# Recommendation forward pass: embedding gather, three field-interaction layers, dense multilayer tower

A Trainium2 kernel in raw Bass, and a series of changes to it. Each change is traced through the code, then its result is given.

The batch of 512 runs in 16 chunks of 32. For each chunk gpsimd gathers embeddings, tensor transposes them, and sync, with scalar for part of chunk 0, stores them to DRAM; sync loads them back as rotated or broadcast tiles. `STEPS` interleaves three interaction layers: vector multiplies pairs of tiles, and tensor contracts the products with weights into the PSUM banks `z`. Products of kind "w" go to tensor whole, while kinds "v" and "g" are split into a high part by scalar and a low part by vector or gpsimd. Scalar applies the bias and ReLU, gpsimd folds the sums into `logits`, and three dense layers follow; counting semaphores order every slot and bank across the engines.

## The inputs

The reference program's inputs, by name, type and shape:

~~~text
dense_ctx: float32 [512, 16]
ids: int32 [512, 39]
tbl_0: float32 [125000, 16]
tbl_1: float32 [1250, 16]
tbl_2: float32 [12500, 16]
tbl_3: float32 [1000, 16]
tbl_4: float32 [1250, 16]
tbl_5: float32 [1250, 16]
tbl_6: float32 [1000, 16]
tbl_7: float32 [1000, 16]
tbl_8: float32 [12500, 16]
tbl_9: float32 [1000, 16]
tbl_10: float32 [12500, 16]
tbl_11: float32 [12500, 16]
tbl_12: float32 [125000, 16]
tbl_13: float32 [12500, 16]
tbl_14: float32 [1250, 16]
tbl_15: float32 [125000, 16]
tbl_16: float32 [12500, 16]
tbl_17: float32 [1000, 16]
tbl_18: float32 [12500, 16]
tbl_19: float32 [125000, 16]
tbl_20: float32 [1000, 16]
tbl_21: float32 [12500, 16]
tbl_22: float32 [12500, 16]
tbl_23: float32 [1250, 16]
tbl_24: float32 [125000, 16]
tbl_25: float32 [12500, 16]
tbl_26: float32 [1000, 16]
tbl_27: float32 [1000, 16]
tbl_28: float32 [12500, 16]
tbl_29: float32 [1250, 16]
tbl_30: float32 [1250, 16]
tbl_31: float32 [125000, 16]
tbl_32: float32 [1000, 16]
tbl_33: float32 [125000, 16]
tbl_34: float32 [12500, 16]
tbl_35: float32 [125000, 16]
tbl_36: float32 [1250, 16]
tbl_37: float32 [1000, 16]
tbl_38: float32 [125000, 16]
W_top1: float32 [272, 512]
b_top1: float32 [512]
W_top2: float32 [512, 256]
b_top2: float32 [256]
W_top3: float32 [256, 1]
L0_rec_w0: float32 [39, 39, 128]
L0_rec_w1: float32 [39, 64, 128]
L0_rec_w2: float32 [39, 64, 128]
L0_rec_b0: float32 [128]
L0_rec_b1: float32 [128]
L0_rec_b2: float32 [128]
~~~

## The kernel

This version passes the check below.

~~~python
import concourse.bass as bass
from concourse import mybir
from contextlib import ExitStack
BATCH, FIELDS, DIM = 512, 39, 16
PART = 128
OUT = 128
KEEP = OUT // 2
SUB = 32
N = DIM * SUB
CHUNKS = BATCH // SUB
BY = PART // SUB
GATHERS = -(-FIELDS // BY)
ROT = FIELDS // 2 + 1
ROT_PER_TILE = PART // FIELDS
T0 = -(-ROT // ROT_PER_TILE)
TURN = FIELDS + 1
ROWS0 = ROT_PER_TILE * TURN
LAST0 = (ROT - (T0 - 1) * ROT_PER_TILE) * TURN
T1 = -(-FIELDS // 2)
SKEW = 11
LAST = T1 - 1
TIMES = 5
LINES = TIMES * FIELDS
GT = 2
G0 = -(-T0 // GT)
G1 = T1 // GT
GROUPS = {0: G0, 1: G1, 2: G1}
KIND = {0: "vwww", 1: "vgwwvwgvww", 2: "gvwgvgwvww"}
TAKEN = {0: (1, 0, 2, 3), 1: (0, 1, 2, 3, 4, 5, 6, 8, 7, 9), 2: (2, 1, 0, 3, 4, 6, 5, 8, 7, 9)}
WHOLE_SLOTS = 4
RAW_SLOTS = 2
PART_SLOTS = {"v": 2, "g": 2}
LAG = 2
HALF_TILE_AT = 8
SECTION = 4
SECTIONS = T1 // SECTION
STORES = 2 * BY
FOLDS = 3
FIRST_ROWS, FIRST_KEPT = 11, 2
H1, H2, DENSE = 512, 256, 16
DENSE_AT = (0, 32, 64)
DENSE_ROWS = DENSE_AT[-1] + DENSE
def tiles_of(layer, g):
    return range(GT * g, min(T0 if layer == 0 else T1 - 1, GT * g + GT))
def groups_of(layer, kind):
    return [g for g in range(GROUPS[layer]) if KIND[layer][g] in kind]
def whole_tiles(layer):
    return [t for g in groups_of(layer, "w") for t in tiles_of(layer, g)]
def split_tiles(layer):
    return [t for g in groups_of(layer, "vg") for t in tiles_of(layer, g)]
def tower(nc, A, fields, out):
    fp32, fp32r, i32 = mybir.dt.float32, mybir.dt.float32r, mybir.dt.int32
    ALU, ACT = mybir.AluOpType, mybir.ActivationFunctionType
    RELU = ACT.Relu
    with ExitStack() as ctx:
        def sb(name, shape, dt=fp32):
            return ctx.enter_context(nc.sbuf_tensor(name, shape, dt))
        def bank(name):
            return ctx.enter_context(nc.psum_tensor(name, [PART, N], fp32))
        def sem(name):
            return ctx.enter_context(nc.semaphore(name))
        W = {n: len(whole_tiles(n)) for n in range(3)}
        P0, P1, P2 = (len(split_tiles(n)) for n in range(3))
        PARTS = P0 + P1 + P2 + 2
        w = [sb(f"w{n}", [PART, W[n], OUT]) for n in range(3)]
        w_high = sb("w_high", [PART, PARTS, OUT], fp32r)
        w_low = sb("w_low", [PART, PARTS, OUT], fp32r)
        wt3 = sb("wt3", [PART, H2 // PART])
        bias = sb("bias", [PART, 3])
        bt1 = sb("bt1", [PART, H1 // PART])
        bt2 = sb("bt2", [PART, H2 // PART])
        ident = sb("ident", [PART, PART])
        ids_all = sb("ids_all", [PART, CHUNKS, GATHERS], i32)
        base = sb("base", [PART, GATHERS], i32)
        rows_all = ids_all
        emb = [sb(f"emb{n}", [PART, GATHERS * DIM]) for n in range(2)]
        xt = sb("xt", [PART, 2, PART])
        rot = sb("rot", [PART, T0, N])
        rep = sb("rep", [ROWS0, N])
        bc = [sb(f"bc{n}", [PART, T1, N]) for n in range(2)]
        whole = sb("whole", [PART, WHOLE_SLOTS, GT, N])
        raw = sb("raw", [PART, RAW_SLOTS, GT, N])
        high = {k: sb(f"high_{k}", [PART, PART_SLOTS[k], GT, N], fp32r) for k in "vg"}
        low = {k: sb(f"low_{k}", [PART, PART_SLOTS[k], GT, N], fp32r) for k in "vg"}
        stack_raw = sb("stack_raw", [PART, N])
        stack = sb("stack", [PART, N], fp32r)
        direct01 = [sb(f"direct01_{n}", [PART, N]) for n in range(2)]
        direct2 = sb("direct2", [PART, N])
        halves = [sb(f"sum{n}", [PART, n * SUB]) for n in (8, 4, 2)]
        logits = sb("logits", [PART, 2, BATCH])
        dense = logits[:, :, :].rearrange("p a b -> p (a b)")[:, 0:BATCH // PART * DENSE_ROWS].rearrange("p (j r) -> p j r", r=DENSE_ROWS)
        dense_parts = sb("dense_parts", [DENSE_ROWS, BATCH], fp32r)
        rows = bc[1][:, :, :].rearrange("p a n -> p (a n)").rearrange("p (t s) -> p t s", s=OUT)
        to_split = rows[:, 0:PARTS, :]
        w0_rev = rows[:, PARTS:PARTS + T0, :]
        wt1 = bc[0][:, 0:2, :]
        wt1_dense = bc[0][0:DENSE_ROWS, 2, :].rearrange("p (a s) -> p a s", s=OUT)
        wt1_parts = w_high[0:DENSE_ROWS, 0:H1 // OUT, :]
        wt2 = bc[0][:, 3:5, :].rearrange("p a (b n) -> p (a b) n", n=H2)
        h1 = whole[:, 0:2].rearrange("p a b n -> p (a b) n")
        h2 = whole[:, 2]
        y = whole[0:1, 3, 0]
        z = [bank(f"z{n}") for n in range(3)]
        xk = [bank(f"xk{n}") for n in range(2)]
        left = bank("left")
        raw_bank = ctx.enter_context(nc.psum_tensor("raw_bank", [PART, GT, N], fp32))
        left0 = left[0:ROWS0, :]
        dense_bank = raw_bank[:, 0]
        h1_banks = (raw_bank[:, 0], left[:, :], raw_bank[:, 1], z[0][:, :])
        ids_in = sem("ids_in")
        w0_in = sem("w0_in")
        split_in = sem("split_in")
        w12_in = sem("w12_in")
        small_in = sem("small_in")
        small_top_in = sem("small_top_in")
        top_in = sem("top_in")
        ident_zero = sem("ident_zero")
        ident_ready = sem("ident_ready")
        w0_ready = sem("w0_ready")
        w_high_ready = sem("w_high_ready")
        w_low_ready = sem("w_low_ready")
        rows_ready = sem("rows_ready")
        gathered = [sem(f"gathered{n}") for n in range(2)]
        transposed = sem("transposed")
        xt_ready = sem("xt_ready")
        stored = sem("stored")
        rep_in = sem("rep_in")
        left_ready = sem("left_ready")
        rot_first = sem("rot_first")
        rot_rest = sem("rot_rest")
        bc_in = [[sem(f"bc_in{b}_{n}") for n in range(SECTIONS)] for b in range(2)]
        whole_ready = sem("whole_ready")
        whole_free = sem("whole_free")
        raw_ready = {k: sem(f"raw_ready_{k}") for k in "vg"}
        high_ready = {k: sem(f"high_ready_{k}") for k in "vg"}
        low_ready = {k: sem(f"low_ready_{k}") for k in "vg"}
        parts_free = {k: sem(f"parts_free_{k}") for k in "vg"}
        stack_ready = sem("stack_ready")
        stack_high = sem("stack_high")
        stack_low = sem("stack_low")
        stack_free = sem("stack_free")
        x_ready = [sem(f"x_ready{n}") for n in range(2)]
        d_ready = [sem(f"d_ready{n}") for n in range(3)]
        d_free01 = sem("d_free01")
        d_free2 = sem("d_free2")
        folded = sem("folded")
        dense_zero = sem("dense_zero")
        dense_in = sem("dense_in")
        dense_t = sem("dense_t")
        dense_high = sem("dense_high")
        top_high = sem("top_high")
        top_parts = sem("top_parts")
        dense_ready = sem("dense_ready")
        h1_done = sem("h1_done")
        h1_ready = sem("h1_ready")
        h2_done = sem("h2_done")
        h2_ready = sem("h2_ready")
        y_done = sem("y_done")
        y_ready = sem("y_ready")
        written = sem("written")
        block = ctx.enter_context(nc.Block())
        CHUNK_ROWS = LINES * N
        ROWS = (ROWS0, PART, PART)
        PHASES = range(1, CHUNKS)
        IN = range(CHUNKS)
        STEPS = [(0, 0), (1, 0), (0, 1), (2, 0), (0, 2), (1, 1)]
        STEPS += [(layer, p + 2 - layer) for p in PHASES for layer in range(3) if p + 2 - layer in IN]
        EACH = [(layer, c, g) for layer, c in STEPS for g in range(GROUPS[layer])]
        NO = {k: {x: n for n, x in enumerate(x for x in EACH if KIND[x[0]][x[2]] == k)} for k in "wvg"}
        WHOLE_NO = NO["w"]
        STACK_NO = {x: n for n, x in enumerate(x for x in STEPS if x[0])}
        FOLDED = [("01", 0), ("01", 1)]
        FOLDED += [x for p in range(1, CHUNKS + 1) for x in (("2", p - 1), ("01", p + 1)) if x[1] in IN]
        FOLD_NO = {x: n for n, x in enumerate(FOLDED)}
        PART_AT = {(layer, t): n for n, (layer, t) in enumerate((m, t) for m in range(3) for t in split_tiles(m))}
        WHOLE_AT = {(m, t): n for m in range(3) for n, t in enumerate(whole_tiles(m))}
        def wholes_to(layer, c):
            return max(WHOLE_NO[layer, c, h] for h in groups_of(layer, "w")) + 1
        def multiplied(engine, layer, c, g):
            for kind, ready in (("w", whole_ready), ("v", raw_ready["v"]), ("g", raw_ready["g"])):
                done = [NO[kind][layer, c, h] for h in groups_of(layer, kind) if h <= g]
                if done:
                    engine.wait_ge(ready, max(done) + 1)
        def turn_bank(c):
            return z[1] if c == 3 else z[2]
        def layer0_read(engine, c):
            multiplied(engine, 0, c, G0 - 1)
        def store_rows(queue, c, part):
            at, turns, again = c * CHUNK_ROWS, GATHERS * N, FIELDS * N
            first, width = (0, PART) if part == 0 else (PART // DIM, (GATHERS - PART // DIM) * DIM)
            for f in range(BY):
                if part and f == BY - 1:
                    width = (FIELDS - f * GATHERS - first) * DIM
                queue.dma_start(bass.AP(fields.tensor, at + f * turns + first * N, [[SUB, width], [again, TIMES], [1, SUB]]),
                                xt[0:width, part, None, f * SUB:(f + 1) * SUB].to_broadcast([width, TIMES, SUB])).then_inc(stored, 16)
        @block.sync
        def _(sp):
            sp.dma_start(ids_all[:, :, :], A["ids"]).then_inc(ids_in, 16)
            sp.dma_start(w[0][0:ROWS0, :, :], A["w0_whole"].rearrange("(t p) s -> p t s", p=ROWS0)).then_inc(w0_in, 16)
            sp.dma_start(to_split[0:ROWS0, 0:P0, :], A["w0_split"].rearrange("(t p) s -> p t s", p=ROWS0)).then_inc(w0_in, 16)
            sp.dma_start(w0_rev[0:ROWS0, :, :], A["w0_rev"].rearrange("(t p) s -> p t s", p=ROWS0)).then_inc(w0_in, 16)
            sp.dma_start(to_split[:, P0:PARTS, :], A["w12_split"].rearrange("(t p) s -> p t s", p=PART)).then_inc(split_in, 16)
            for layer in (1, 2):
                sp.dma_start(w[layer][:, :, :], A[f"w{layer}_whole"].rearrange("(t p) s -> p t s", p=PART)).then_inc(w12_in, 16)
            def store(c):
                sp.wait_ge(xt_ready, 2 * (c + 1))
                store_rows(sp, c, 0)
                if c:
                    store_rows(sp, c, 1)
                sp.wait_ge(stored, (c + 1) * 16 * STORES)
            def load_rotations(c):
                at = c * CHUNK_ROWS
                if c > 1:
                    sp.wait_ge(left_ready, c - 1)
                elif c:
                    layer0_read(sp, 0)
                for r in range(ROT_PER_TILE):
                    src = bass.AP(fields.tensor, at, [[N, TURN], [1, N]])
                    sp.dma_start(rep[r * TURN:(r + 1) * TURN, :], src).then_inc(rep_in, 16)
                if c > 1:
                    layer0_read(sp, c - 1)
                for first, last, arrived in ((0, GT, rot_first), (GT, T0, rot_rest)):
                    src = bass.AP(fields.tensor, at + first * ROT_PER_TILE * N, [[N, PART], [ROT_PER_TILE * N, last - first], [1, N]])
                    sp.dma_start(rot[:, first:last, :], src).then_inc(arrived, 16)
            def load_broadcasts(c, sections=range(SECTIONS)):
                at, b = c * CHUNK_ROWS, c % 2
                if c == 1:
                    sp.wait_ge(w0_ready, 2)
                    sp.wait_ge(w_high_ready, 2)
                    sp.wait_ge(w_low_ready, 2)
                for n in sections:
                    first, end = SECTION * n, min(LAST, SECTION * (n + 1))
                    if c >= 2:
                        multiplied(sp, 2, c - 2, (end - 1) // GT)
                    src = bass.AP(fields.tensor, at + (SKEW * first % FIELDS) * N, [[N, PART], [SKEW * N, end - first], [1, N]])
                    sp.dma_start(bc[b][:, first:end, :], src).then_inc(bc_in[b][n], 16)
                if SECTIONS - 1 not in sections:
                    return
                if c >= 2:
                    sp.wait_ge(stack_ready, STACK_NO[2, c - 2] + 1)
                for half in range(2):
                    src = bass.AP(fields.tensor, at + (SKEW * LAST % FIELDS) * N, [[N, KEEP], [1, N]])
                    sp.dma_start(bc[b][half * KEEP:(half + 1) * KEEP, LAST, :], src).then_inc(bc_in[b][SECTIONS - 1], 16)
            store(0)
            load_rotations(0)
            load_broadcasts(0, range(2))
            store(1)
            load_broadcasts(0, range(2, SECTIONS))
            load_rotations(1)
            load_broadcasts(1)
            store(2)
            load_rotations(2)
            for c in range(3, CHUNKS + 1):
                if c in IN:
                    store(c)
                    load_rotations(c)
                load_broadcasts(c - 1)
            multiplied(sp, 2, CHUNKS - 2, G1 - 1)
            sp.wait_ge(stack_ready, STACK_NO[2, CHUNKS - 2] + 1)
            sp.dma_start(wt1[:, :, :], A["W_top1"][0:2 * OUT, :].rearrange("(t p) n -> p t n", p=PART)).then_inc(top_in, 16)
            for row in DENSE_AT:
                sp.dma_start(wt1_dense[row:row + DENSE, :, :], A["W_top1"][2 * OUT:2 * OUT + DENSE, :].rearrange("p (a s) -> p a s", s=OUT)).then_inc(top_in, 16)
            sp.dma_start(wt2[:, :, :], A["W_top2"].rearrange("(t p) n -> p t n", p=PART)).then_inc(top_in, 16)
            sp.wait_ge(y_ready, 1)
            sp.dma_start(out.rearrange("(a b) c -> a (b c)", a=1), y).then_inc(written, 16)
            sp.wait_ge(written, 16)
        @block.gpsimd
        def _(pool):
            pool.memset(dense[:, :, :], 0.0).then_inc(dense_zero, 1)
            pool.memset(ident[:, :], 0.0).then_inc(ident_zero, 1)
            pool.wait_ge(ident_zero, 1)
            pool.affine_select(out=ident[:, :], in_=ident[:, :], compare_op=ALU.not_equal, fill=1.0,
                               base=0, pattern=[[-1, PART]], channel_multiplier=1).then_inc(ident_ready, 1)
            pool.wait_ge(ids_in, 32)
            pool.tensor_tensor(rows_all[:, :, :], ids_all[:, :, :], base[:, None, :].to_broadcast([PART, CHUNKS, GATHERS]), ALU.add).then_inc(rows_ready, 1)
            pool.wait_ge(rows_ready, 1)
            def gather(c, columns=range(GATHERS)):
                if c >= 2:
                    pool.wait_ge(transposed, c - 1)
                for j in columns:
                    pool.indirect_dma_start(emb[c % 2][:, j * DIM:(j + 1) * DIM], None, A["tables"],
                                            bass.IndirectOffsetOnAxis(rows_all[:, c, j:j + 1], 0)).then_inc(gathered[c % 2], 16)
            def stack_part(layer, c):
                pool.wait_ge(stack_high, STACK_NO[layer, c] + 1)
                pool.tensor_tensor(stack[0:KEEP, :], stack_raw[0:KEEP, :], stack[0:KEEP, :], ALU.subtract).then_inc(stack_low, 1)
            def low_part(layer, c, i):
                k, m = NO["g"][layer, c, groups_of(layer, "g")[i]], ROWS[layer]
                pool.wait_ge(high_ready["g"], k + 1)
                pool.tensor_tensor(low["g"][0:m, k % PART_SLOTS["g"]], raw[0:m, k % RAW_SLOTS], high["g"][0:m, k % PART_SLOTS["g"]], ALU.subtract).then_inc(low_ready["g"], 1)
            def sums(n, src, column, c, read, read_to):
                width = N // 2
                pool.tensor_tensor(halves[0][:, :], src[:, 0:width], src[:, width:2 * width], ALU.add).then_inc(read, 1)
                pool.wait_ge(read, read_to)
                pool.tensor_tensor(halves[1][:, :], halves[0][:, 0:width // 2], halves[0][:, width // 2:width], ALU.add).then_inc(folded, 1)
                pool.wait_ge(folded, n + 1)
                pool.tensor_tensor(halves[2][:, :], halves[1][:, 0:width // 4], halves[1][:, width // 4:width // 2], ALU.add).then_inc(folded, 1)
                pool.wait_ge(folded, n + 2)
                pool.tensor_tensor(logits[:, column, c * SUB:(c + 1) * SUB], halves[2][:, 0:SUB], halves[2][:, SUB:2 * SUB], ALU.add).then_inc(folded, 1)
            def fold01(c):
                pool.wait_ge(d_ready[0], c + 1)
                pool.wait_ge(d_ready[1], c + 1)
                sums(FOLDS * FOLD_NO["01", c], direct01[c % 2], 0, c, d_free01, c + 1)
            def fold2(c):
                pool.wait_ge(d_ready[2], c + 1)
                sums(FOLDS * FOLD_NO["2", c], direct2, 1, c, d_free2, c + 1)
            for c in range(3):
                gather(c)
            low_part(1, 0, 0)
            gather(3, range(0, 2))
            low_part(1, 0, 1)
            gather(3, range(2, 5))
            stack_part(1, 0)
            low_part(2, 0, 0)
            gather(3, range(5, 8))
            low_part(2, 0, 1)
            gather(3, range(8, GATHERS))
            low_part(2, 0, 2)
            fold01(0)
            stack_part(2, 0)
            gather(4, range(0, 3))
            low_part(1, 1, 0)
            gather(4, range(3, 6))
            low_part(1, 1, 1)
            gather(4, range(6, 8))
            stack_part(1, 1)
            gather(4, range(8, GATHERS))
            fold01(1)
            for p in range(1, CHUNKS + 1):
                more, third, second = p + 4 in IN, p + 1 in IN, p in IN
                if more:
                    gather(p + 4, range(0, 3))
                fold2(p - 1)
                if third:
                    low_part(1, p + 1, 0)
                if more:
                    gather(p + 4, range(3, 5))
                if third:
                    low_part(1, p + 1, 1)
                if more:
                    gather(p + 4, range(5, 6))
                if third:
                    stack_part(1, p + 1)
                if second:
                    low_part(2, p, 0)
                    low_part(2, p, 1)
                if more:
                    gather(p + 4, range(6, 9))
                if second:
                    low_part(2, p, 2)
                if more:
                    gather(p + 4, range(9, GATHERS))
                if third:
                    fold01(p + 1)
                if second:
                    stack_part(2, p)
        @block.scalar
        def _(act):
            act.dma_start(base[:, :], A["base"]).then_inc(ids_in, 16)
            for layer in range(3):
                act.dma_start(bias[:, layer:layer + 1], A[f"L0_rec_b{layer}"].rearrange("(s a) -> s a", a=1)).then_inc(small_in, 16)
            act.wait_ge(dense_zero, 1)
            for row in DENSE_AT:
                act.dma_start(dense[:, :, row:row + DENSE], A["dense_ctx"].rearrange("(j p) c -> p j c", p=PART)).then_inc(dense_in, 16)
            with nc.allow_non_contiguous_dma(reason="small columns"):
                act.dma_start(wt3[:, :], A["W_top3"].rearrange("(t p) n -> p (t n)", p=PART)).then_inc(small_top_in, 16)
                act.dma_start(bt1[:, :], A["b_top1"].rearrange("(t p) -> p t", p=PART)).then_inc(small_top_in, 16)
                act.dma_start(bt2[:, :], A["b_top2"].rearrange("(t p) -> p t", p=PART)).then_inc(small_top_in, 16)
            def turned(c):
                act.wait_ge(transposed, c + 1)
                if c:
                    act.wait_ge(stored, c * 16 * STORES)
                rest = GATHERS * DIM - PART
                turn = turn_bank(c)
                act.activation(xt[:, 0, :], turn[:, 0:PART], ACT.Copy).then_inc(xt_ready, 1)
                act.activation(xt[0:rest, 1, :], turn[0:rest, PART:2 * PART], ACT.Copy).then_inc(xt_ready, 1)
            def left_factor(c):
                act.wait_ge(rep_in, (c + 1) * 16 * ROT_PER_TILE)
                layer0_read(act, c - 1)
                act.activation(left0, rep[:, :], ACT.Copy).then_inc(left_ready, 1)
            def high_parts(layer, c, first=0, end=GATHERS):
                for g in groups_of(layer, "vg")[first:end]:
                    kind = KIND[layer][g]
                    k, m, slots = NO[kind][layer, c, g], ROWS[layer], PART_SLOTS[kind]
                    src = raw_bank[0:m] if kind == "v" else raw[0:m, k % RAW_SLOTS]
                    act.wait_ge(raw_ready[kind], k + 1)
                    if k >= slots:
                        act.wait_ge(parts_free[kind], k + 1 - slots)
                    act.activation(high[kind][0:m, k % slots], src, ACT.Copy).then_inc(high_ready[kind], 1)
            def stack_part(layer, c):
                n = STACK_NO[layer, c]
                act.wait_ge(stack_ready, n + 1)
                if n:
                    act.wait_ge(stack_free, n)
                act.activation(stack[:, :], stack_raw[:, :], ACT.Copy).then_inc(stack_high, 1)
            def kept(layer):
                for half in range(2):
                    act.activation(xk[layer][half * KEEP:(half + 1) * KEEP, :], z[layer][0:KEEP, :], RELU, bias=bias[0:KEEP, layer:layer + 1]).then_inc(x_ready[layer], 1)
            def layer0_out(c):
                act.wait_ge(whole_free, wholes_to(0, c))
                if c >= 2:
                    act.wait_ge(d_free01, c - 1)
                if not c:
                    kept(0)
                act.activation(direct01[c % 2][0:KEEP, :], z[0][KEEP:OUT, :], RELU, bias=bias[KEEP:OUT, 0:1]).then_inc(d_ready[0], 1)
                if c:
                    multiplied(act, 1, c - 1, G1 - 1)
                    kept(0)
            def layer1_direct(c):
                act.wait_ge(stack_free, STACK_NO[1, c] + 1)
                if c >= 2:
                    act.wait_ge(d_free01, c - 1)
                act.activation(direct01[c % 2][KEEP:OUT, :], z[1][KEEP:OUT, :], RELU, bias=bias[KEEP:OUT, 1:2]).then_inc(d_ready[1], 1)
            def layer1_kept(c):
                if c:
                    multiplied(act, 2, c - 1, G1 - 1)
                kept(1)
            def layer2_out(c):
                act.wait_ge(stack_free, STACK_NO[2, c] + 1)
                if c:
                    act.wait_ge(d_free2, c)
                act.activation(direct2[:, :], z[2][:, :], RELU, bias=bias[:, 2:3]).then_inc(d_ready[2], 1)
            act.wait_ge(small_in, 48)
            act.wait_ge(dense_t, 1)
            act.activation(dense_parts[:, :], dense_bank[0:DENSE_ROWS, :], ACT.Copy).then_inc(dense_high, 1)
            act.wait_ge(w0_ready, 2)
            act.activation(w_high[0:ROWS0, 0:P0, :], to_split[0:ROWS0, 0:P0, :], ACT.Copy).then_inc(w_high_ready, 1)
            act.wait_ge(split_in, 16)
            act.activation(w_high[:, P0:PARTS, :], to_split[:, P0:PARTS, :], ACT.Copy).then_inc(w_high_ready, 1)
            turned(0)
            act.wait_ge(xt_ready, 2)
            store_rows(act, 0, 1)
            turned(1)
            high_parts(0, 0)
            layer0_out(0)
            high_parts(1, 0)
            stack_part(1, 0)
            left_factor(1)
            layer1_direct(0)
            layer1_kept(0)
            high_parts(0, 1)
            turned(2)
            high_parts(2, 0, 0, 2)
            layer0_out(1)
            high_parts(2, 0, 2)
            stack_part(2, 0)
            left_factor(2)
            high_parts(0, 2)
            turned(3)
            high_parts(1, 1)
            stack_part(1, 1)
            left_factor(3)
            layer0_out(2)
            for p in range(1, CHUNKS + 1):
                if p + 2 in IN:
                    high_parts(0, p + 2)
                if p == 1:
                    layer1_direct(1)
                    layer1_kept(1)
                if p == CHUNKS:
                    act.wait_ge(top_in, 80)
                    act.wait_ge(stack_free, STACK_NO[1, CHUNKS - 1] + 1)
                    act.activation(wt1_parts, wt1_dense, ACT.Copy).then_inc(top_high, 1)
                layer2_out(p - 1)
                if p + 1 in IN:
                    high_parts(1, p + 1, 0, 3)
                if p + 3 in IN:
                    turned(p + 3)
                if p + 1 in IN:
                    high_parts(1, p + 1, 3)
                    stack_part(1, p + 1)
                if p in IN:
                    high_parts(2, p, 0, 2)
                if p + 2 in IN:
                    layer0_out(p + 2)
                if p in IN:
                    high_parts(2, p, 2, 4)
                if p + 1 in IN:
                    layer1_direct(p + 1)
                if p in IN:
                    high_parts(2, p, 4)
                if p + 3 in IN:
                    left_factor(p + 3)
                if p in IN:
                    stack_part(2, p)
                if p + 1 in IN:
                    layer1_kept(p + 1)
            act.wait_ge(small_top_in, 48)
            act.wait_ge(whole_free, len(WHOLE_NO))
            for m in range(H1 // PART):
                act.wait_ge(h1_done, m + 1)
                act.activation(h1[:, m, :], h1_banks[m], RELU, bias=bt1[:, m:m + 1]).then_inc(h1_ready, 1)
            for m in range(H2 // PART):
                act.wait_ge(h2_done, m + 1)
                act.activation(h2[:, m, :], z[1 + m][:, :], RELU, bias=bt2[:, m:m + 1]).then_inc(h2_ready, 1)
            act.wait_ge(y_done, 1)
            act.activation(y, xk[0][0:1, :], ACT.Copy).then_inc(y_ready, 1)
        @block.vector
        def _(dve):
            dve.wait_ge(w0_in, 48)
            nc.vector.tensor_tensor(w[0][0:ROWS0, :, :], w[0][0:ROWS0, :, :], w0_rev[0:ROWS0, 0:W[0], :], ALU.add).then_inc(w0_ready, 1)
            nc.vector.tensor_tensor(to_split[0:ROWS0, 0:P0, :], to_split[0:ROWS0, 0:P0, :], w0_rev[0:ROWS0, W[0]:T0, :], ALU.add).then_inc(w0_ready, 1)
            dve.wait_ge(w_high_ready, 1)
            dve.wait_ge(w0_ready, 2)
            nc.vector.tensor_tensor(w_low[0:ROWS0, 0:P0, :], to_split[0:ROWS0, 0:P0, :], w_high[0:ROWS0, 0:P0, :], ALU.subtract).then_inc(w_low_ready, 1)
            dve.wait_ge(split_in, 16)
            dve.wait_ge(w_high_ready, 2)
            nc.vector.tensor_tensor(w_low[:, P0:PARTS, :], to_split[:, P0:PARTS, :], w_high[:, P0:PARTS, :], ALU.subtract).then_inc(w_low_ready, 1)
            lower = slice(DENSE_AT[1], DENSE_AT[1] + DENSE)
            dve.wait_ge(dense_high, 1)
            nc.vector.tensor_tensor(dense_parts[lower, :], dense_bank[lower, :], dense_parts[lower, :], ALU.subtract).then_inc(dense_ready, 1)
            pending = []
            def low_part(layer, c, g):
                k, m, slots = NO["v"][layer, c, g], ROWS[layer], PART_SLOTS["v"]
                dve.wait_ge(high_ready["v"], k + 1)
                nc.vector.tensor_tensor(low["v"][0:m, k % slots], raw_bank[0:m], high["v"][0:m, k % slots], ALU.subtract).then_inc(low_ready["v"], 1)
            def lows(age):
                for x in pending:
                    x[0] += 1
                while pending and pending[0][0] >= age:
                    low_part(*pending.pop(0)[1])
            def product(layer, c, g, left, right):
                m = ROWS[layer]
                if KIND[layer][g] == "v":
                    k = NO["v"][layer, c, g]
                    if k:
                        dve.wait_ge(low_ready["v"], k)
                    else:
                        dve.wait_ge(dense_ready, 1)
                    nc.vector.tensor_tensor(raw_bank[0:m], left, right, ALU.mult).then_inc(raw_ready["v"], 1)
                    pending.append([-1, (layer, c, g)])
                elif KIND[layer][g] == "g":
                    k = NO["g"][layer, c, g]
                    if k >= RAW_SLOTS:
                        dve.wait_ge(low_ready["g"], k + 1 - RAW_SLOTS)
                    nc.vector.tensor_tensor(raw[0:m, k % RAW_SLOTS], left, right, ALU.mult).then_inc(raw_ready["g"], 1)
                else:
                    n = WHOLE_NO[layer, c, g]
                    if n >= WHOLE_SLOTS:
                        dve.wait_ge(whole_free, n + 1 - WHOLE_SLOTS)
                    tiles = tiles_of(layer, g)
                    rows = LAST0 if layer == 0 and T0 - 1 in tiles else m
                    nc.vector.tensor_tensor(whole[0:rows, n % WHOLE_SLOTS, 0:len(tiles)], left, right, ALU.mult).then_inc(whole_ready, 1)
            def layer0(c):
                if c:
                    dve.wait_ge(left_ready, c)
                else:
                    dve.wait_ge(rep_in, 16 * ROT_PER_TILE)
                left = left0 if c else rep
                dve.wait_ge(rot_first, (c + 1) * 16)
                for g in range(G0):
                    if g == 1:
                        dve.wait_ge(rot_rest, (c + 1) * 16)
                    tiles = tiles_of(0, g)
                    m = LAST0 if T0 - 1 in tiles else ROWS0
                    product(0, c, g, rot[0:m, tiles[0]:tiles[-1] + 1, :], left[0:m, None, :].to_broadcast([m, len(tiles), N]))
                    lows(LAG)
            def half_tile(layer, c):
                b, n = c % 2, STACK_NO[layer, c]
                if layer == 1:
                    dve.wait_ge(bc_in[b][SECTIONS - 1], (c // 2 + 1) * 48)
                if n:
                    dve.wait_ge(stack_low, n)
                nc.vector.tensor_tensor(stack_raw[:, :], bc[b][:, LAST, :], xk[layer - 1][:, :], ALU.mult).then_inc(stack_ready, 1)
                lows(LAG)
            def fields_layer(layer, c):
                b, x = c % 2, xk[layer - 1]
                dve.wait_ge(x_ready[layer - 1], 2 * (c + 1))
                for g in range(G1):
                    if g == HALF_TILE_AT:
                        half_tile(layer, c)
                    if layer == 1 and g % (SECTION // GT) == 0:
                        n = g // (SECTION // GT)
                        dve.wait_ge(bc_in[b][n], (c // 2 + 1) * (16 if n < SECTIONS - 1 else 48))
                    tiles = tiles_of(layer, g)
                    product(layer, c, g, bc[b][:, tiles[0]:tiles[-1] + 1, :], x[:, None, :].to_broadcast([PART, len(tiles), N]))
                    lows(LAG)
            for layer, c in STEPS:
                if layer:
                    fields_layer(layer, c)
                else:
                    layer0(c)
            lows(-2)
            dve.wait_ge(top_high, 1)
            lower = slice(DENSE_AT[2], DENSE_AT[2] + DENSE)
            nc.vector.tensor_tensor(wt1_parts[lower, :, :], wt1_dense[lower, :, :], wt1_parts[lower, :, :], ALU.subtract).then_inc(top_parts, 1)
        @block.tensor
        def _(pe):
            def transposes(c):
                pe.wait_ge(gathered[c % 2], (c // 2 + 1) * 16 * GATHERS)
                if c:
                    pe.wait_ge(xt_ready, 2 * c)
                if c == 3:
                    pe.wait_ge(x_ready[1], 2)
                    pe.wait_ge(d_ready[1], 1)
                elif c > 3:
                    pe.wait_ge(d_ready[2], c - 3)
                turn = turn_bank(c)
                nc.tensor.transpose(turn[:, 0:PART], emb[c % 2][:, 0:PART], ident[:, :])
                rest = GATHERS * DIM - PART
                nc.tensor.transpose(turn[0:rest, PART:2 * PART], emb[c % 2][:, PART:PART + rest], ident[:, :]).then_inc(transposed, 1)
            def split_group(layer, c, g):
                kind, m = KIND[layer][g], ROWS[layer]
                k, slots = NO[kind][layer, c, g], PART_SLOTS[kind]
                pe.wait_ge(low_ready[kind], k + 1)
                for u, t in enumerate(tiles_of(layer, g)):
                    n, out_z = PART_AT[layer, t], z[layer][:, :]
                    first = t == GT * TAKEN[layer][0]
                    nc.tensor.matmul(out_z, w_high[0:m, n, :], high[kind][0:m, k % slots, u], start=first, stop=False)
                    nc.tensor.matmul(out_z, w_low[0:m, n, :], high[kind][0:m, k % slots, u], start=False, stop=False)
                    ins = nc.tensor.matmul(out_z, w_high[0:m, n, :], low[kind][0:m, k % slots, u], start=False, stop=False)
                ins.then_inc(parts_free[kind], 1)
            def whole_group(layer, c, g):
                k = WHOLE_NO[layer, c, g]
                pe.wait_ge(whole_ready, k + 1)
                for u, t in enumerate(tiles_of(layer, g)):
                    m = LAST0 if layer == 0 and t == T0 - 1 else ROWS[layer]
                    ins = nc.tensor.matmul(z[layer][:, :], w[layer][0:m, WHOLE_AT[layer, t], :], whole[0:m, k % WHOLE_SLOTS, u],
                                           start=(t == GT * TAKEN[layer][0]), stop=(layer == 0 and t == T0 - 1))
                ins.then_inc(whole_free, 1)
            def stacked(layer, c):
                n = PARTS - 3 + layer
                pe.wait_ge(stack_low, STACK_NO[layer, c] + 1)
                nc.tensor.matmul(z[layer][:, :], w_high[:, n, :], stack[:, :], start=False, stop=False)
                nc.tensor.matmul(z[layer][:, :], w_low[:, n, :], stack[:, :], start=False, stop=True).then_inc(stack_free, 1)
            def keep_busy(times):
                for _ in range(times):
                    nc.tensor.matmul(z[1][:, :], ident[:, :], w[1][:, 0:N // OUT, :], start=True, stop=True)
            def one_layer(layer, c):
                if c:
                    pe.wait_ge(d_ready[layer], c)
                    if layer < 2:
                        pe.wait_ge(x_ready[layer], 2 * c)
                if (layer, c) == (1, 1):
                    pe.wait_ge(xt_ready, 8)
                if layer == 2:
                    pe.wait_ge(xt_ready, 2 * min(CHUNKS, c + 4) if c else 6)
                for g in TAKEN[layer]:
                    if KIND[layer][g] == "w":
                        whole_group(layer, c, g)
                    else:
                        split_group(layer, c, g)
                    if (layer, c, g) == (0, 0, TAKEN[0][0]):
                        transposes(1)
                if layer:
                    stacked(layer, c)
            pe.wait_ge(ident_ready, 1)
            pe.wait_ge(dense_in, 48)
            for j in range(BATCH // PART):
                ins = nc.tensor.transpose(dense_bank[0:DENSE_ROWS, j * PART:(j + 1) * PART], dense[:, j, :], ident[:, :])
            ins.then_inc(dense_t, 1)
            transposes(0)
            pe.wait_ge(w0_ready, 2)
            pe.wait_ge(w12_in, 32)
            pe.wait_ge(w_low_ready, 2)
            pe.wait_ge(dense_ready, 1)
            keep_busy(FIRST_ROWS)
            for layer, c in STEPS:
                one_layer(layer, c)
                if layer == 0 and c == 0:
                    keep_busy(FIRST_KEPT)
                if layer and c == 0:
                    transposes(layer + 1)
                if layer == 0 and c >= 3 and c + 1 in IN:
                    transposes(c + 1)
            pe.wait_ge(top_in, 80)
            pe.wait_ge(top_parts, 1)
            pe.wait_ge(xt_ready, 2 * CHUNKS)
            pe.wait_ge(x_ready[0], 2 * CHUNKS)
            pe.wait_ge(d_ready[0], CHUNKS)
            for m in range(H1 // PART):
                nc.tensor.matmul(h1_banks[m], wt1_parts[:, m, :], dense_parts[:, :], start=True, stop=False)
            for at, width, last in ((0, BATCH - SUB, False), (BATCH - SUB, SUB, True)):
                pe.wait_ge(folded, FOLDS * (FOLD_NO["2", CHUNKS - 1 if last else CHUNKS - 2] + 1))
                if not last:
                    pe.wait_ge(folded, FOLDS * (FOLD_NO["01", CHUNKS - 1] + 1))
                for m in range(H1 // PART):
                    for t in range(2):
                        ins = nc.tensor.matmul(h1_banks[m][:, at:at + width], wt1[:, t, m * PART:(m + 1) * PART], logits[:, t, at:at + width],
                                               start=False, stop=(last and t == 1))
                    if last:
                        ins.then_inc(h1_done, 1)
            pe.wait_ge(x_ready[1], 2 * CHUNKS)
            pe.wait_ge(d_ready[1], CHUNKS)
            pe.wait_ge(d_ready[2], CHUNKS)
            for t in range(H1 // PART):
                pe.wait_ge(h1_ready, t + 1)
                for m in range(H2 // PART):
                    ins = nc.tensor.matmul(z[1 + m][:, :], wt2[:, t, m * PART:(m + 1) * PART], h1[:, t, :], start=(t == 0), stop=(t == H1 // PART - 1))
                    if t == H1 // PART - 1:
                        ins.then_inc(h2_done, 1)
            multiplied(pe, 1, CHUNKS - 1, G1 - 1)
            for t in range(H2 // PART):
                pe.wait_ge(h2_ready, t + 1)
                ins = nc.tensor.matmul(xk[0][0:1, :], wt3[:, t:t + 1], h2[:, t, :], start=(t == 0), stop=(t == H2 // PART - 1))
            ins.then_inc(y_done, 1)
def kernel(**inputs):
    import numpy as _np
    import concourse.bacc as _bacc
    from concourse import mybir as _mybir
    from concourse.bass_utils import run_bass_kernel_spmd as _run
    nc = _bacc.Bacc("TRN2", target_bir_lowering=False, num_devices=1, dynamic_dma_scratch_size=8192)
    given = {k: _np.ascontiguousarray(v) for k, v in inputs.items()
             if k not in ("L0_rec_w0", "L0_rec_w1", "L0_rec_w2", "ids") and not k.startswith("tbl_")}
    tables = [_np.asarray(inputs[f"tbl_{f}"]) for f in range(FIELDS)]
    given["tables"] = _np.concatenate(tables, axis=0)
    starts = [0]
    for t in tables:
        starts.append(starts[-1] + t.shape[0])
    ids = _np.zeros((BY * GATHERS, BATCH), _np.int32)
    ids[0:FIELDS] = _np.asarray(inputs["ids"]).T
    given["ids"] = _np.ascontiguousarray(ids.reshape(BY, GATHERS, CHUNKS, SUB).transpose(0, 3, 2, 1).reshape(PART, CHUNKS, GATHERS))
    base = _np.zeros(BY * GATHERS, _np.int32)
    base[0:FIELDS] = starts[0:FIELDS]
    given["base"] = _np.repeat(base.reshape(BY, GATHERS), SUB, axis=0)
    w0 = _np.asarray(inputs["L0_rec_w0"])
    r, i = _np.arange(ROT)[:, None], _np.arange(FIELDS)[None, :]
    j = (i + r) % FIELDS
    fwd, rev = _np.zeros((2, T0 * ROT_PER_TILE, TURN, OUT), w0.dtype)
    fwd[0:ROT, 0:FIELDS] = w0[i + 0 * r, j]
    rev[1:ROT, 0:FIELDS] = w0[j, i + 0 * r][1:]
    fwd, rev = fwd.reshape(T0, ROWS0, OUT), rev.reshape(T0, ROWS0, OUT)
    given["w0_whole"] = _np.ascontiguousarray(fwd[whole_tiles(0)].reshape(-1, OUT))
    given["w0_split"] = _np.ascontiguousarray(fwd[split_tiles(0)].reshape(-1, OUT))
    given["w0_rev"] = _np.ascontiguousarray(rev[whole_tiles(0) + split_tiles(0)].reshape(-1, OUT))
    t, p = _np.arange(T1)[:, None], _np.arange(PART)[None, :]
    p = _np.where(t == LAST, p % KEEP, p)
    field, channel = (SKEW * t + p) % FIELDS, p % KEEP
    w1, w2 = (_np.asarray(inputs[f"L0_rec_w{n}"])[field, channel] for n in (1, 2))
    given["w1_whole"] = _np.ascontiguousarray(w1[whole_tiles(1)].reshape(-1, OUT))
    given["w2_whole"] = _np.ascontiguousarray(w2[whole_tiles(2)].reshape(-1, OUT))
    given["w12_split"] = _np.concatenate([w1[split_tiles(1)], w2[split_tiles(2)], w1[[LAST]], w2[[LAST]]]).reshape(-1, OUT)
    arrays, aps = {}, {}
    for name, a in given.items():
        arrays["in_" + name] = a
        aps[name] = nc.dram_tensor("in_" + name, a.shape, _mybir.dt.from_np(a.dtype), kind="ExternalInput").ap()
    fields = nc.dram_tensor("fields", (CHUNKS * LINES * N,), _mybir.dt.float32).ap()
    out = nc.dram_tensor("out_y", (BATCH, 1), _mybir.dt.float32, kind="ExternalOutput").ap()
    tower(nc, aps, fields, out)
    result = _run(nc, [arrays], core_ids=[0])
    return result.results[0]["out_y"]
~~~

## The check

Each version is built for the chip and then run in the instruction-level simulator with its race detector on. The run must end, and the outputs must be finite and agree with the reference within bounds. A version can fail by a data race (a PSUM bank conflict among them), a semaphore race, a deadlock, NaN or inf, wrong values, a read of memory that it has not written, or a refusal by the build. The simulator fills memory that was never written with NaN and refuses most reads of bytes that still belong to an earlier tile.

## Change 1, to the kernel above

~~~diff
--- before.py
+++ after.py
@@ -25,8 +25,8 @@
 G0 = -(-T0 // GT)
 G1 = T1 // GT
 GROUPS = {0: G0, 1: G1, 2: G1}
-KIND = {0: "vwww", 1: "vgwwvwgvww", 2: "gvwgvgwvww"}
-TAKEN = {0: (1, 0, 2, 3), 1: (0, 1, 2, 3, 4, 5, 6, 8, 7, 9), 2: (2, 1, 0, 3, 4, 6, 5, 8, 7, 9)}
+KIND = {0: "vwww", 1: "vwgvgwvgww", 2: "vgwvwggvww"}
+TAKEN = {0: (1, 0, 2, 3), 1: (1, 0, 2, 3, 5, 4, 6, 8, 7, 9), 2: (2, 0, 1, 4, 3, 8, 5, 9, 6, 7)}
 WHOLE_SLOTS = 4
 RAW_SLOTS = 2
 PART_SLOTS = {"v": 2, "g": 2}
@@ -308,12 +308,13 @@
             low_part(1, 0, 0)
             gather(3, range(0, 2))
             low_part(1, 0, 1)
-            gather(3, range(2, 5))
+            gather(3, range(2, 4))
+            low_part(1, 0, 2)
             stack_part(1, 0)
+            gather(3, range(4, 6))
             low_part(2, 0, 0)
-            gather(3, range(5, 8))
+            gather(3, range(6, GATHERS))
             low_part(2, 0, 1)
-            gather(3, range(8, GATHERS))
             low_part(2, 0, 2)
             fold01(0)
             stack_part(2, 0)
@@ -321,34 +322,34 @@
             low_part(1, 1, 0)
             gather(4, range(3, 6))
             low_part(1, 1, 1)
-            gather(4, range(6, 8))
+            low_part(1, 1, 2)
             stack_part(1, 1)
-            gather(4, range(8, GATHERS))
+            gather(4, range(6, GATHERS))
             fold01(1)
             for p in range(1, CHUNKS + 1):
                 more, third, second = p + 4 in IN, p + 1 in IN, p in IN
                 if more:
-                    gather(p + 4, range(0, 3))
+                    gather(p + 4, range(0, 2))
                 fold2(p - 1)
                 if third:
                     low_part(1, p + 1, 0)
                 if more:
-                    gather(p + 4, range(3, 5))
+                    gather(p + 4, range(2, 5))
                 if third:
                     low_part(1, p + 1, 1)
+                    low_part(1, p + 1, 2)
+                    stack_part(1, p + 1)
                 if more:
                     gather(p + 4, range(5, 6))
-                if third:
-                    stack_part(1, p + 1)
                 if second:
                     low_part(2, p, 0)
+                if more:
+                    gather(p + 4, range(6, 8))
+                if second:
                     low_part(2, p, 1)
-                if more:
-                    gather(p + 4, range(6, 9))
-                if second:
                     low_part(2, p, 2)
                 if more:
-                    gather(p + 4, range(9, GATHERS))
+                    gather(p + 4, range(8, GATHERS))
                 if third:
                     fold01(p + 1)
                 if second:
@@ -451,8 +452,6 @@
             left_factor(3)
             layer0_out(2)
             for p in range(1, CHUNKS + 1):
-                if p + 2 in IN:
-                    high_parts(0, p + 2)
                 if p == 1:
                     layer1_direct(1)
                     layer1_kept(1)
@@ -461,6 +460,8 @@
                     act.wait_ge(stack_free, STACK_NO[1, CHUNKS - 1] + 1)
                     act.activation(wt1_parts, wt1_dense, ACT.Copy).then_inc(top_high, 1)
                 layer2_out(p - 1)
+                if p + 2 in IN:
+                    high_parts(0, p + 2)
                 if p + 1 in IN:
                     high_parts(1, p + 1, 0, 3)
                 if p + 3 in IN:
@@ -473,11 +474,11 @@
                 if p + 2 in IN:
                     layer0_out(p + 2)
                 if p in IN:
-                    high_parts(2, p, 2, 4)
+                    high_parts(2, p, 2, 5)
                 if p + 1 in IN:
                     layer1_direct(p + 1)
                 if p in IN:
-                    high_parts(2, p, 4)
+                    high_parts(2, p, 5)
                 if p + 3 in IN:
                     left_factor(p + 3)
                 if p in IN:
~~~

The change reassigns groups of layers 1 and 2 among engines through KIND and TAKEN, and reorders gathers, low parts and high parts on gpsimd and scalar to suit. Two things are to be checked: whether each "v" `product` finds the previous group's `low_part` already issued by `lows(LAG)`, and whether TAKEN consumes each kind in NO order, as the `whole_free` and `parts_free` counts require.

A "v" `product` appends its group to `pending` at age -1. The `lows(LAG)` after it makes that 0, and the second further call makes it 2, when `low_part` is issued. Vector makes one call per group and one in `half_tile` before group 8. The "v" groups are 0, 3, 6 in layer 1, 0, 3, 7 in layer 2 and 0 in layer 0. Calls from one "v" product to the next number 3, 3, 5, then 3, 4, 4, then 4. None is below 3, so `dve.wait_ge(low_ready["v"], k)` awaits an issued subtraction. Layer 0's high part now follows `layer2_out(p - 1)`, which needs no product of that step or a later one.

`whole_free` and `parts_free` only count, so each kind must leave in NO order. TAKEN[1] takes "w" 1, 5, 8, 9, "v" 0, 3, 6 and "g" 2, 4, 7. TAKEN[2] takes "w" 2, 4, 8, 9, "v" 0, 3, 7 and "g" 1, 5, 6. All ascend, as NO numbers them. Scalar's slices cover the six split groups of each of these layers once, and gpsimd issues three low parts for each. In `high_parts(2, p, 2, 5)` group 6 awaits group 1 of the same step, which tensor takes without needing `layer1_direct(p + 1)`.

Verdict: it passes the check.

Result: the version passed the check.

## Change 2, to the kernel above

~~~diff
--- before.py
+++ after.py
@@ -412,7 +412,7 @@
                 act.activation(direct01[c % 2][KEEP:OUT, :], z[1][KEEP:OUT, :], RELU, bias=bias[KEEP:OUT, 1:2]).then_inc(d_ready[1], 1)
             def layer1_kept(c):
                 if c:
-                    multiplied(act, 2, c - 1, G1 - 1)
+                    act.wait_ge(stack_ready, STACK_NO[2, c - 1] + 1)
                 kept(1)
             def layer2_out(c):
                 act.wait_ge(stack_free, STACK_NO[2, c] + 1)
~~~

The change makes `layer1_kept` wait on `stack_ready` for layer 2 of chunk c - 1 in place of the `multiplied` waits over all its groups. Two things are to be checked: whether `STACK_NO[2, c - 1] + 1` counts the `half_tile` of that layer and chunk, and whether every vector read of `xk[1]` for chunk c - 1 has finished before `kept(1)` overwrites it.

Each `half_tile` raises `stack_ready` once, in the order of `STEPS`. The steps of layers 1 and 2 run (1, 0), (2, 0), (1, 1), (1, 2), (2, 1), so STACK_NO[2, 1] is 4 and the wait for c = 2 asks for 5. That is the half tile of layer 2, chunk 1, so the count names the intended instruction.

`fields_layer` calls `half_tile` `if g == HALF_TILE_AT`, ahead of the products of groups 8 and 9. In layer 2 both are "w" products reading `x[:, None, :]`, where x is `xk[1]`, and they raise `whole_ready`. For c = 1, `layer1_direct(1)` first awaits chunk 1's layer 1 on tensor, whose `whole_ready` counts include those two products of chunk 0. For c = 2, `stack_part(2, 1)` has already awaited 5, so the new wait holds nothing. `kept(1)` writes partitions 0-63 of the bank while group 8's product reads all 128. The Trainium skill's page "PSUM — Partial Sum Buffer" makes that a collision.

Verdict: it fails with a data race.

Result: the version failed with a data race.

~~~text
PsumBankConflict: PSUM bank conflict (core 0): Activation WRITE(xk1) and the earlier DVE READ(xk1) both use PSUM bank 4, partitions 0-31, and nothing orders them: the earlier instruction is DVE instruction #93 and engine Activation is only synchronized with DVE instructions through #92. Two engines may not access one 2048-byte PSUM bank within the same 32-partition quadrant at the same time, reads included and whether or not their bytes overlap (here partitions 0-127 on DVE and 0-63 on Activation): the bank is one single-ported RAM per partition and the hardware does not arbitrate. On trn2 the NEFF runs to completion and NRT reports TRAINIUM_NC_ERROR_TYPE_PSUM_COLLISION (NRT_EXEC_COMPLETED_WITH_ERR, code 1004), a colliding read can return corrupted data and a colliding Activation or DVE write is mostly dropped; measured for every pairing of a PE write, an Activation read or write and a DVE read or write in one block, clean across quadrants and across banks. Order the two with a semaphore wait, or put them on different banks. (neuron-cc's scheduler fences such pairs, in a pass concourse does not run; Tile serializes the accesses to each PSUM bank.)
[cut]
~~~

## Change 3, on top of change 1

This one passes the check and is taken as given; a later change starts from it.

~~~diff
--- before.py
+++ after.py
@@ -452,6 +452,8 @@
             left_factor(3)
             layer0_out(2)
             for p in range(1, CHUNKS + 1):
+                if p + 2 in IN:
+                    high_parts(0, p + 2)
                 if p == 1:
                     layer1_direct(1)
                     layer1_kept(1)
@@ -460,8 +462,6 @@
                     act.wait_ge(stack_free, STACK_NO[1, CHUNKS - 1] + 1)
                     act.activation(wt1_parts, wt1_dense, ACT.Copy).then_inc(top_high, 1)
                 layer2_out(p - 1)
-                if p + 2 in IN:
-                    high_parts(0, p + 2)
                 if p + 1 in IN:
                     high_parts(1, p + 1, 0, 3)
                 if p + 3 in IN:
@@ -474,11 +474,11 @@
                 if p + 2 in IN:
                     layer0_out(p + 2)
                 if p in IN:
-                    high_parts(2, p, 2, 5)
+                    high_parts(2, p, 2, 4)
                 if p + 1 in IN:
                     layer1_direct(p + 1)
                 if p in IN:
-                    high_parts(2, p, 5)
+                    high_parts(2, p, 4)
                 if p + 3 in IN:
                     left_factor(p + 3)
                 if p in IN:
~~~

## Change 4, on top of change 3

~~~diff
--- before.py
+++ after.py
@@ -452,8 +452,6 @@
             left_factor(3)
             layer0_out(2)
             for p in range(1, CHUNKS + 1):
-                if p + 2 in IN:
-                    high_parts(0, p + 2)
                 if p == 1:
                     layer1_direct(1)
                     layer1_kept(1)
@@ -462,6 +460,8 @@
                     act.wait_ge(stack_free, STACK_NO[1, CHUNKS - 1] + 1)
                     act.activation(wt1_parts, wt1_dense, ACT.Copy).then_inc(top_high, 1)
                 layer2_out(p - 1)
+                if p + 2 in IN:
+                    high_parts(0, p + 2)
                 if p + 1 in IN:
                     high_parts(1, p + 1, 0, 3)
                 if p + 3 in IN:
@@ -474,7 +474,7 @@
                 if p + 2 in IN:
                     layer0_out(p + 2)
                 if p in IN:
-                    high_parts(2, p, 2, 4)
+                    high_parts(2, p, 2, 5)
                 if p + 1 in IN:
                     layer1_direct(p + 1)
                 if p in IN:
~~~

The change moves `high_parts(0, p + 2)` after `layer2_out(p - 1)` and extends the middle layer 2 call to `high_parts(2, p, 2, 5)`. Two things are to be checked: whether `layer2_out(p - 1)` can finish while vector still awaits `high_ready["v"]` for layer 0, and whether the layer 2 calls of an iteration write each split group's `high` slot, and raise its `high_ready`, exactly once.

`layer2_out(p - 1)` waits for `stack_free` of layer 2, chunk p - 1, and for `d_free2` from `fold2(p - 2)`. Vector issues every product and low part of that layer and chunk before it starts layer 0 of chunk p + 2. Scalar made their high parts and `stack_part(2, p - 1)` earlier. The call therefore finishes although vector awaits `high_ready["v"]`, and the first place holds.

Layer 2's split groups are 0, 1, 3, 5, 6, 7. `high_parts(2, p, 2, 5)` covers indices 2, 3, 4, and `high_parts(2, p, 4)` still begins at 4, so group 6, of kind "g", is copied twice. At p = 1 it is "g" number 14: both copies write slot 0 of `high["g"]`, and both await `parts_free["g"]` 13. Between them stands `layer1_direct(2)`, whose `stack_free` comes from the earlier layer 1 step and whose `d_free01` comes from `fold01(0)`. Nothing signals the first copy's end to the second, so two writes of one slot are unordered. The repeat also raises `high_ready["g"]` once too often, letting later low parts start early, but only on completion; the write is met first.

Verdict: it fails with a data race.

Result: the version failed with a data race.

~~~text
RaceCondition: Single-core race (core 0)
WRITE(high_g) without proper synchronization with prior op WRITE(high_g) which is Activation instruction #86, but this WRITE is only synchronized with Activation instructions through #84.
Prior Instruction I-1959 : ACT Activation wait:S[parts_free_g]>=13 out=[dt.float32r@high_g_set:[[2048, 128], [1, 1024]]] in=[dt.float32@raw_set:[[2048, 128], [1, 1024]], 0, 1, 0] func=ActivationFunctionType.Copy  update:S[high_ready_g]++1
Current Instruction I-1965 : ACT Activation wait:S[parts_free_g]>=13 out=[dt.float32r@high_g_set:[[2048, 128], [1, 1024]]] in=[dt.float32@raw_set:[[2048, 128], [1, 1024]], 0, 1, 0] func=ActivationFunctionType.Copy  update:S[high_ready_g]++1
~~~

## Change 5, to the kernel above

~~~diff
--- before.py
+++ after.py
@@ -688,7 +688,7 @@
                     ins = nc.tensor.matmul(z[1 + m][:, :], wt2[:, t, m * PART:(m + 1) * PART], h1[:, t, :], start=(t == 0), stop=(t == H1 // PART - 1))
                     if t == H1 // PART - 1:
                         ins.then_inc(h2_done, 1)
-            multiplied(pe, 1, CHUNKS - 1, G1 - 1)
+            pe.wait_ge(stack_ready, len(STACK_NO))
             for t in range(H2 // PART):
                 pe.wait_ge(h2_ready, t + 1)
                 ins = nc.tensor.matmul(xk[0][0:1, :], wt3[:, t:t + 1], h2[:, t, :], start=(t == 0), stop=(t == H2 // PART - 1))
~~~

The change replaces tensor's `multiplied` waits for layer 1 of the last chunk, ahead of the final matmuls into `xk[0]`, with one wait for `stack_ready` to reach `len(STACK_NO)`. Two things are to be checked: whether that count is reached only after every layer 1 product reading `xk[0]` has finished, and whether no product that vector issues after the last `half_tile` reads `xk[0]`.

`STEPS` ends with (1, 15), (2, 14), (2, 15). STACK_NO has 32 entries, one for each `half_tile` of layers 1 and 2, so count 32 is the half tile of layer 2, chunk 15. Before it, `fields_layer(2, 15)` awaits `x_ready[1]` 32, which needs `layer1_kept(15)`. On scalar that follows `layer1_direct(15)`, which awaits `stack_free` 30. Tensor raises that after awaiting `whole_ready` or `low_ready` for all ten groups of layer 1, chunk 15, and `stack_low` for its half tile. Each of those counts follows its product, so every layer 1 read of `xk[0]` has ended by 32.

After the last half tile vector issues groups 8 and 9 of layer 2, where `b, x = c % 2, xk[layer - 1]` gives `xk[1]`. The low parts read only `raw_bank` and `high["v"]`, and the closing subtraction reads `wt1_dense` and `wt1_parts` in SBUF. None touches `xk[0]`. Scalar's last `kept(0)` is covered by `pe.wait_ge(x_ready[0], 2 * CHUNKS)`, so the final matmuls have the bank to themselves.

Verdict: it passes the check.

Result: the version passed the check.
